# A change to a kernel

A Trainium2 kernel in Tile for eight cores. Each change is traced through the code before it is run; then its result is given, and at the end why.

## The inputs

From the reference program:

~~~python
kernel_name = 'mk_adj_resnorm_d2_adj_r2_ea862b'
~~~

The reference program's inputs, by name, type and shape, before any split over the cores:

~~~text
x: bfloat16 [4096, 256]
adj: bfloat16 [4096, 4096]
L0_gnn_W1: bfloat16 [256, 256]
L0_gnn_b1: bfloat16 [256]
L0_gnn_asrc1: bfloat16 [256]
L0_gnn_adst1: bfloat16 [256]
L0_gnn_W2: bfloat16 [256, 256]
L0_gnn_b2: bfloat16 [256]
L0_gnn_asrc2: bfloat16 [256]
L0_gnn_adst2: bfloat16 [256]
L1_gnn_wq0: bfloat16 [256, 256]
L1_gnn_bq0: bfloat16 [256]
L1_gnn_wk0: bfloat16 [256, 256]
L1_gnn_bk0: bfloat16 [256]
L1_gnn_wv0: bfloat16 [256, 256]
L1_gnn_bv0: bfloat16 [256]
L1_gnn_wres: bfloat16 [256, 256]
L1_gnn_bres: bfloat16 [256]
L1_gnn_wq1: bfloat16 [256, 256]
L1_gnn_bq1: bfloat16 [256]
L1_gnn_wk1: bfloat16 [256, 256]
L1_gnn_bk1: bfloat16 [256]
L1_gnn_wv1: bfloat16 [256, 256]
L1_gnn_bv1: bfloat16 [256]
~~~

## The kernel

This version passes the check below.

~~~python
from contextlib import ExitStack
import concourse.bass as bass
import concourse.tile as tile
from concourse import mybir
BF = mybir.dt.bfloat16
F32 = mybir.dt.float32
ALU = mybir.AluOpType
ACTF = mybir.ActivationFunctionType
AX = mybir.AxisListType
GROUPS = [list(range(8))]
SAFE = 30.0
XW = 272
def input_shard_spec():
    return {"adj": (("core_a", "core_b", "hbm"), None)}
def kernel(tc, ins, outs):
    with ExitStack() as es:
        _body(tc, tc.nc, ins, outs[0], es)
def _weave(fg, bg, per):
    bg = iter(bg)
    for _ in fg:
        for _ in range(per):
            f = next(bg, None)
            if f is not None:
                f()
    for f in bg:
        f()
def _body(tc, nc, ins, out, es):
    V, S, G, T = nc.vector, nc.scalar, nc.gpsimd, nc.tensor
    keep = es.enter_context(tc.sbuf_pool(name="keep", bufs=1))
    work = es.enter_context(tc.sbuf_pool(name="work", bufs=2))
    ps_big = es.enter_context(tc.psum_pool(name="ps_big", bufs=2))
    ps_tp = es.enter_context(tc.psum_pool(name="ps_tp", bufs=2))
    ps_mi = es.enter_context(tc.psum_pool(name="ps_mi", bufs=2))
    def K(shape, dt, name):
        return keep.tile(shape, dt, name=name)
    def tp_tile():
        return ps_tp.tile([128, 1024], BF, name="tp")
    def mi_tile():
        return ps_mi.tile([128, 512], F32, name="mi")
    def big_tile():
        return ps_big.tile([128, 1024], F32, name="big")
    adjT = K([128, 4, 8, 512], BF, "adjT")
    h1a = [K([128, 8, XW], BF, f"h1a{r}") for r in range(4)]
    ssa = K([128, 8, 8], F32, "ssa")
    ident = K([128, 128], BF, "ident")
    ones = K([128, 128], BF, "ones")
    xown = K([128, 4, XW], BF, "xown")
    x1f = K([128, 4, 256], F32, "x1f")
    h1s = K([128, 4, XW], BF, "h1s")
    x1s = K([128, 4, XW], BF, "x1s")
    x1Ts = K([128, 4, 2, 128], BF, "x1Ts")
    epsc = K([128, 4], F32, "epsc")
    V.memset(epsc[:], -0.5)
    pid = nc.sync.partition_id()
    G.memset(ident[:], 0.0)
    G.affine_select(out=ident[:], in_=ident[:], compare_op=ALU.not_equal, fill=1.0, base=0,
                    pattern=[[-1, 128]], channel_multiplier=1)
    G.memset(ones[:], 1.0)
    g_mask = ExitStack()
    gat = g_mask.enter_context(tc.sbuf_pool(name="gat", bufs=1))
    g_x = ExitStack()
    gx = g_x.enter_context(tc.sbuf_pool(name="gx", bufs=1))
    g_st = ExitStack()
    early = g_st.enter_context(tc.sbuf_pool(name="early", bufs=1, side="right"))
    stage = g_st.enter_context(tc.sbuf_pool(name="stage", bufs=3, side="right"))
    defer1 = g_st.enter_context(tc.sbuf_pool(name="defer1", bufs=16, side="right"))
    mask = gat.tile([128, 4, 8, 512], BF, name="mask")
    xall = gx.tile([128, 8, 4, XW], BF, name="xall")
    def load_w(name, pool=keep):
        t = pool.tile([128, 2, 256], BF, name="w_" + name)
        nc.sync.dma_start(out=t[:], in_=ins[name].rearrange("(c p) d -> p c d", p=128))
        return t
    def load_row(name):
        t = K([128, 256], BF, "r_" + name)
        G.memset(t[:], 0.0)
        nc.sync.dma_start(out=t[0:1, :], in_=ins[name][:].unsqueeze(0))
        return t
    def load_bc(name):
        t = early.tile([128, 256], BF, name="bc_" + name)
        nc.sync.dma_start(out=t[:], in_=ins[name][:].partition_broadcast(128))
        return t
    def load_col(name):
        t = K([128, 2], BF, "c_" + name)
        nc.sync.dma_start(out=t[:], in_=ins[name].rearrange("(c p) -> p c", p=128), allow_slow_non_contiguous=True)
        return t
    nc.sync.dma_start(out=xown[:, :, 0:256],
                      in_=ins["x"][bass.ds(pid * 512, 512), :].rearrange("(r p) d -> p r d", p=128))
    G.memset(xown[:, :, 256:XW], 1.0)
    W1 = load_w("L0_gnn_W1")
    a1s, a1d = load_bc("L0_gnn_asrc1"), load_bc("L0_gnn_adst1")
    G.memset(xall[:, :, :, 256:257], 1.0)
    stages = []
    W = {}
    for R in range(8):
        st = stage.tile([128, 4, 512], BF, name="st")
        nc.sync.dma_start(out=st[:], in_=ins["adj"].rearrange("(r p) j -> p r j", p=128)[:, :, R * 512:(R + 1) * 512])
        nc.sync.dma_start(out=xall[:, R, :, 0:256],
                          in_=ins["x"][R * 512:(R + 1) * 512, :].rearrange("(r p) d -> p r d", p=128))
        stages.append(st)
        if R == 0:
            adiag = early.tile([128, 4, 128], BF, name="adiag")
            for r in range(4):
                nc.sync.dma_start(out=adiag[:, r, :],
                                  in_=ins["adj"][r * 128:(r + 1) * 128, bass.ds(pid * 512 + r * 128, 128)])
        if R == 1:
            W2 = load_w("L0_gnn_W2")
            a2s, a2d = load_bc("L0_gnn_asrc2"), load_bc("L0_gnn_adst2")
            b1r, b1c, b2r = load_row("L0_gnn_b1"), load_col("L0_gnn_b1"), load_row("L0_gnn_b2")
        if R == 3:
            wq = [load_w(f"L1_gnn_wq{i}", early) for i in range(2)]
            wk = [load_w(f"L1_gnn_wk{i}", early) for i in range(2)]
            bqc = [load_col(f"L1_gnn_bq{i}") for i in range(2)]
        if R == 4:
            wv = [load_w(f"L1_gnn_wv{i}", early) for i in range(2)]
            wres = load_w("L1_gnn_wres", early)
            bvr = [load_row(f"L1_gnn_bv{i}") for i in range(2)]
            bresr = load_row("L1_gnn_bres")
    def score_vectors(Wm, a_s, a_d, tag):
        wc = K([128, 2, 2], F32, "wc" + tag)
        for c in range(2):
            for k, a in enumerate((a_s, a_d)):
                junk = work.tile([128, 256], F32, name="y4", bufs=4)
                V.scalar_tensor_tensor(out=junk[:], in0=Wm[:, c, :], scalar=1.0, in1=a[:], op0=ALU.mult,
                                       op1=ALU.mult, accum_out=wc[:, c, k:k + 1])
        hi = K([128, 2, 2], BF, "whi" + tag)
        lo = K([128, 2, 2], BF, "wlo" + tag)
        V.tensor_copy(out=hi[:], in_=wc[:])
        V.tensor_tensor(out=lo[:], in0=wc[:], in1=hi[:], op=ALU.subtract)
        rep = K([128, 2, 2, 128], BF, "wrep" + tag)
        for k, t in enumerate((hi, lo)):
            for c in range(2):
                V.tensor_scalar(out=rep[:, k, c, :], in0=ones[:], scalar1=t[:, c, 1:2], scalar2=None, op0=ALU.mult)
        return hi, lo, rep
    def score_cols(hi, lo, xTc, dst):
        ps = mi_tile()
        n = 0
        for c in range(2):
            for t in (hi, lo):
                T.matmul(ps[:, 0:2], xTc(c), t[:, c, :], start=(n == 0), stop=(n == 3))
                n += 1
        V.tensor_copy(out=dst, in_=ps[:, 0:2])
    def tpose(src):
        tp = tp_tile()
        for c in range(2):
            T.transpose(tp[:, c * 128:(c + 1) * 128], src[:, c * 128:(c + 1) * 128], ident[:])
        return tp[:, 0:256].rearrange("p (c r) -> p c r", c=2)
    def ecopy(eng, out, in_):
        if eng is S:
            S.copy(out=out, in_=in_)
        else:
            eng.tensor_copy(out=out, in_=in_)
    def gather(cc, sem, dst, src):
        inc = cc.remote_dma_broadcast_einops(dst, src, remote_sem=sem, repeat="R p f -> S p R f")
        cc.wait_inc(sem, inc, acquire=[dst])
    def flatT(t):
        return t.rearrange("p c i -> p (c i)")
    cc_stack = ExitStack()
    cc = cc_stack.enter_context(tc.collective(
        replica_groups=GROUPS, sems=5, shared_outs=[ssa[:]] + [t[:] for t in h1a]))
    sems = list(cc.sems)
    hi1, lo1, rep1 = score_vectors(W1, a1s, a1d, "1")
    xoT = early.tile([128, 4, 2, 128], BF, name="xoT")
    for r in range(4):
        ecopy(S, xoT[:, r], tpose(xown[:, r, :]))
    sc1 = K([128, 4, 2], F32, "sc1")
    for r in range(4):
        score_cols(hi1, lo1, lambda c: xoT[:, r, c, :], sc1[:, r, :])
    ss_send = K([128, 8], F32, "ss_send")
    V.memset(ss_send[:], 0.0)
    V.tensor_copy(out=ss_send[:, 0:4], in_=sc1[:, :, 0])
    V.tensor_copy(out=ss_send[:, 4:8], in_=sc1[:, :, 1])
    gather(cc, sems[0], ssa[:], ss_send[:])
    adj0 = K([128, 4], F32, "adj0")
    for r in range(4):
        junk = work.tile([128, 256], F32, name="y4", bufs=4)
        V.scalar_tensor_tensor(out=junk[:, 0:128], in0=adiag[:, r, :], scalar=1.0, in1=ident[:], op0=ALU.mult,
                               op1=ALU.mult, accum_out=adj0[:, r:r + 1])
    V.tensor_scalar(out=adj0[:], in0=adj0[:], scalar1=0.0, scalar2=None, op0=ALU.is_equal)
    def gat_factors(sc, xT4, rep, tag):
        ps = mi_tile()
        n = 0
        for c in range(2):
            for k in range(2):
                T.matmul(ps[:], rep[:, k, c, :], xT4[:, :, c, :], start=(n == 0), stop=(n == 3))
                n += 1
        Gt = gat.tile([128, 512], BF, name="G" + tag)
        S.activation(out=Gt[:], in_=ps[:], func=ACTF.Exp, scale=0.8)
        ug = K([128, 3, 4], F32, "ug" + tag)
        S.activation(out=ug[:, 0, :], in_=sc[:, :, 0], func=ACTF.Exp)
        S.activation(out=ug[:, 1, :], in_=sc[:, :, 0], func=ACTF.Exp, scale=0.2)
        S.activation(out=ug[:, 2, :], in_=sc[:, :, 1], func=ACTF.Exp, scale=0.8)
        V.tensor_tensor(out=ug[:, 0, :], in0=ug[:, 0, :], in1=ug[:, 2, :], op=ALU.mult)
        V.tensor_tensor(out=ug[:, 0, :], in0=ug[:, 0, :], in1=ug[:, 1, :], op=ALU.max)
        V.tensor_tensor(out=ug[:, 0, :], in0=ug[:, 0, :], in1=adj0[:], op=ALU.mult)
        Dg = gat.tile([128, 4, 128], BF, name="Dg" + tag)
        for r in range(4):
            V.tensor_scalar(out=Dg[:, r, :], in0=ident[:], scalar1=ug[:, 0, r:r + 1], scalar2=None, op0=ALU.mult)
        return Gt, Dg
    def guard(maxes, tag):
        m = K([128, 1], F32, "gm" + tag)
        V.tensor_reduce(out=m[:], in_=maxes, axis=AX.X, op=ALU.max)
        ok = K([128, 1], BF, "gok" + tag)
        V.tensor_scalar(out=ok[:], in0=m[:], scalar1=SAFE, scalar2=None, op0=ALU.is_le)
        ps = mi_tile()
        T.matmul(ps[:, 0:1], ones[:], ok[:], start=True, stop=True)
        bad = K([128, 1], mybir.dt.int32, "gbad" + tag)
        V.tensor_scalar(out=bad[:], in0=ps[:, 0:1], scalar1=127.5, scalar2=None, op0=ALU.is_lt)
        return nc.values_load(bad[0:1, 0:1], min_val=0, max_val=1)
    def true_max_gat(Z, sc, hl, x_own, x_of, lateP):
        a = work.tile([128, 512], F32, name="slow_a", bufs=1)
        sd = work.tile([128, 3, 4], F32, name="slow_s", bufs=1)
        nm = work.tile([128, 3, 4], F32, name="slow_m", bufs=1)
        V.tensor_copy(out=sd[:, 0, :], in_=sc[:, :, 1])
        V.tensor_scalar(out=sd[:, 1, :], in0=sc[:, :, 1], scalar1=0.2, scalar2=None, op0=ALU.mult)
        V.tensor_tensor(out=sd[:, 2, :], in0=sc[:, :, 0], in1=sc[:, :, 1], op=ALU.add)
        V.scalar_tensor_tensor(out=sd[:, 2, :], in0=sd[:, 2, :], scalar=0.2, in1=sd[:, 2, :], op0=ALU.mult, op1=ALU.max)
        V.tensor_scalar(out=nm[:, 0, :], in0=sd[:, 2, :], scalar1=-1.0, scalar2=None, op0=ALU.mult)
        def steps(use):
            with tc.For_i(0, 8) as R:
                bc = mi_tile()
                for r in range(4):
                    for q in range(2):
                        dg = work.tile([128, 128], BF, name="slow_d", bufs=2)
                        V.tensor_scalar(out=dg[:], in0=ident[:], scalar1=hl[q][:, r, bass.ds(R, 1)], scalar2=None,
                                        op0=ALU.mult)
                        T.matmul(bc[:, r * 128:(r + 1) * 128], ones[:], dg[:], start=(q == 0), stop=(q == 1))
                for rt in range(4):
                    S.activation(out=a[:], in_=bc[:], func=ACTF.Identity, bias=sd[:, 1, rt:rt + 1], scale=0.2)
                    V.scalar_tensor_tensor(out=a[:], in0=bc[:], scalar=sd[:, 0, rt:rt + 1], in1=a[:], op0=ALU.add,
                                           op1=ALU.max)
                    tp = tp_tile()
                    for r in range(4):
                        m = work.tile([128, 128], BF, name="slow_d", bufs=2)
                        V.tensor_copy(out=m[:], in_=mask[:, r, bass.ds(R, 1), rt * 128:(rt + 1) * 128]
                                      .rearrange("p a i -> p (a i)"))
                        T.transpose(tp[:, r * 128:(r + 1) * 128], m[:], ident[:])
                    pen = work.tile([128, 512], BF, name="E", bufs=3)
                    V.tensor_scalar(out=pen[:], in0=tp[:, 0:512], scalar1=-1.0, scalar2=1e30, op0=ALU.add, op1=ALU.mult)
                    V.tensor_tensor(out=a[:], in0=a[:], in1=pen[:], op=ALU.add)
                    use(R, rt)
        def row_max(R, rt):
            V.tensor_reduce(out=nm[:, 1, rt:rt + 1], in_=a[:], axis=AX.X, op=ALU.max, negate=True)
            V.tensor_tensor(out=nm[:, 0, rt:rt + 1], in0=nm[:, 0, rt:rt + 1], in1=nm[:, 1, rt:rt + 1], op=ALU.min)
        steps(row_max)
        V.tensor_tensor(out=nm[:, 2, :], in0=sd[:, 2, :], in1=nm[:, 0, :], op=ALU.add)
        S.activation(out=nm[:, 2, :], in_=nm[:, 2, :], func=ACTF.Exp)
        V.tensor_tensor(out=nm[:, 2, :], in0=nm[:, 2, :], in1=adj0[:], op=ALU.mult)
        for P in lateP:
            V.memset(P[:], 0.0)
        for rt in range(4):
            Zr = Z[rt // 2][:, rt % 2, 0:257]
            if rt >= 2:
                T.matmul(Zr, ident[:], x_own[:, rt, 0:257], start=False, stop=True)
            dg = work.tile([128, 128], BF, name="slow_d", bufs=2)
            V.tensor_scalar(out=dg[:], in0=ident[:], scalar1=nm[:, 2, rt:rt + 1], scalar2=None, op0=ALU.mult)
            T.matmul(Zr, dg[:], x_own[:, rt, 0:257], start=True, stop=False)
        def add_keys(R, rt):
            P = work.tile([128, 512], BF, name="E", bufs=3)
            S.activation(out=P[:], in_=a[:], func=ACTF.Exp, bias=nm[:, 0, rt:rt + 1], scale=1.0)
            tp = tp_tile()
            for r in range(4):
                T.transpose(tp[:, r * 128:(r + 1) * 128], P[:, r * 128:(r + 1) * 128], ident[:])
            PT = work.tile([128, 8, 128], BF, name="PT", bufs=3)
            V.tensor_copy(out=PT[:, 0:4, :], in_=tp[:, 0:512].rearrange("p (k i) -> p k i", k=4))
            for r in range(4):
                T.matmul(Z[rt // 2][:, rt % 2, 0:257], PT[:, r, :], x_of(r, R), start=False, stop=False)
        steps(add_keys)
        for rt in range(2):
            T.matmul(Z[0][:, rt, 0:257], lateP[0][:, 0:128], x_own[:, rt, 0:257], start=False, stop=True)
    def edge_tile(n, Gt, u, v, r, R, pool, bufs=None):
        E = work.tile([128, 512], BF, name="E", bufs=3)
        V.tensor_scalar(out=E[:], in0=Gt[:], scalar1=u, scalar2=v, op0=ALU.mult, op1=ALU.max)
        P = pool.tile([128, 512], BF, name="Pm", **({} if bufs is None else dict(bufs=bufs)))
        eng = G if n % 5 in (1, 3) else V
        eng.tensor_tensor(out=P[:], in0=E[:], in1=mask[:, r, R, :], op=ALU.mult)
        return P
    def edge_mm(Z, P, rts, x, stop):
        for rt in rts:
            T.matmul(Z[rt // 2][:, rt % 2, 0:257], P[:, rt * 128:(rt + 1) * 128], x, start=False, stop=stop)
    G1, Dg1 = gat_factors(sc1, xoT, rep1, "1")
    uv1 = K([128, 2, 8, 4], F32, "uv1")
    S.activation(out=uv1[:, 0], in_=ssa[:, :, 0:4], func=ACTF.Exp)
    S.activation(out=uv1[:, 1], in_=ssa[:, :, 0:4], func=ACTF.Exp, scale=0.2)
    def z_start(Dg, xo):
        Z = [big_tile().rearrange("p (a b) -> p a b", a=2) for _ in range(2)]
        for r in range(4):
            T.matmul(Z[r // 2][:, r % 2, 0:257], Dg[:, r, :], xo[:, r, 0:257], start=True, stop=False)
        return Z
    Z = z_start(Dg1, xown)
    late, lateP = [], []
    gmx1 = K([128, 1], F32, "gmx1")
    V.tensor_reduce(out=gmx1[:], in_=ssa[:], axis=AX.XY, op=ALU.max, apply_absolute_value=True)
    bad1 = guard(gmx1[:], "1")
    def adj_block(R, rr):
        tp = tp_tile().rearrange("p (a i) -> p a i", a=2)
        for k in range(2):
            r = rr * 2 + k
            for rt in range(4):
                T.transpose(tp[:, k, rt * 128:(rt + 1) * 128], stages[R][:, rt, r * 128:(r + 1) * 128], ident[:])
        S.copy(out=adjT[:, rr * 2:rr * 2 + 2, R, :], in_=tp)
        V.tensor_scalar(out=mask[:, rr * 2:rr * 2 + 2, R, :], in0=adjT[:, rr * 2:rr * 2 + 2, R, :], scalar1=0.0,
                        scalar2=None, op0=ALU.not_equal)
    adj_block(0, 0)
    for n in range(32):
        R, r = n // 4, n % 4
        if n % 2 == 0 and n < 30:
            adj_block((n + 2) // 4, (n + 2) % 4 // 2)
        P = edge_tile(n, G1, uv1[:, 0, R, r:r + 1], uv1[:, 1, R, r:r + 1], r, R, defer1)
        x = xall[:, R, r, 0:257]
        if n < 16:
            edge_mm(Z, P, range(4), x, False)
        else:
            edge_mm(Z, P, (0, 1), x, n == 31)
            lateP.append(P)
            late.append(lambda P=P, x=x, n=n: edge_mm(Z, P, (2, 3), x, n == 31))
    def split_scores(src):
        hb = work.tile([128, 8], BF, name="slow_b", bufs=1)
        hl = [work.tile([128, 4, 8], F32, name=f"slow_h{q}", bufs=1) for q in range(2)]
        for r in range(4):
            V.tensor_copy(out=hb[:], in_=src(r))
            V.tensor_copy(out=hl[0][:, r, :], in_=hb[:])
            V.tensor_tensor(out=hl[1][:, r, :], in0=src(r), in1=hl[0][:, r, :], op=ALU.subtract)
        return hl
    with tc.If(bad1):
        true_max_gat(Z, sc1, split_scores(lambda r: ssa[:, :, r]), xown,
                     lambda r, R: xall[:, bass.ds(R, 1), r, 0:257].rearrange("p a d -> p (a d)"), lateP)
    hi2, lo2, rep2 = score_vectors(W2, a2s, a2d, "2")
    def gat_out(Zs, rts, ZTs):
        Zns = []
        for r in rts:
            Zr = Zs[r // 2][:, r % 2, :]
            rl = work.tile([128, 1], F32, name="rl", bufs=4)
            V.reciprocal(out=rl[:], in_=Zr[:, 256:257])
            Zn = work.tile([128, 256], BF, name="Zn4", bufs=4)
            S.activation(out=Zn[:], in_=Zr[:, 0:256], func=ACTF.Copy, scale=rl[:])
            Zns.append(Zn)
        yield
        for Zn in Zns:
            ZT = work.tile([128, 2, 128], BF, name="ZT4", bufs=4)
            ecopy(V, ZT[:], tpose(Zn))
            ZTs.append(ZT)
        yield
    sc2 = K([128, 4, 2], F32, "sc2")
    h1T = K([128, 4, 2, 128], BF, "h1T")
    b1cf = K([128, 2], F32, "b1cf")
    V.tensor_copy(out=b1cf[:], in_=b1c[:])
    G.memset(h1s[:, :, 256:XW], 1.0)
    def epilogue1(rts):
        ZTs = []
        yield from gat_out(Z, rts, ZTs)
        for r, ZT in zip(rts, ZTs):
            ps2 = mi_tile()
            for o in range(2):
                for c in range(2):
                    T.matmul(ps2[:, o * 128:(o + 1) * 128], W1[:, c, o * 128:(o + 1) * 128], ZT[:, c, :],
                             start=(c == 0), stop=(c == 1))
                S.activation(out=h1T[:, r, o, :], in_=ps2[:, o * 128:(o + 1) * 128], func=ACTF.Relu,
                             bias=b1cf[:, o:o + 1])
            yield
        for r, ZT in zip(rts, ZTs):
            ps = mi_tile()
            T.matmul(ps[:, 0:256], ones[:], b1r[:], start=True, stop=False)
            for c in range(2):
                T.matmul(ps[:, 0:256], ZT[:, c, :], W1[:, c, :], start=False, stop=(c == 1))
            V.tensor_scalar(out=h1s[:, r, 0:256], in0=ps[:, 0:256], scalar1=0.0, scalar2=None, op0=ALU.max)
            yield
        for r in rts:
            score_cols(hi2, lo2, lambda c: h1T[:, r, c, :], sc2[:, r, :])
            V.tensor_copy(out=h1s[:, r, 258:259], in_=sc2[:, r, 0:1])
            V.tensor_tensor(out=h1s[:, r, 259:260], in0=sc2[:, r, 0:1], in1=h1s[:, r, 258:259], op=ALU.subtract)
            gather(cc, sems[1 + r], h1a[r][:], h1s[:, r, :])
            yield
    _weave(epilogue1((0, 1)), late, 2)
    A, qb, wvT, bvb = [], [], [], []
    def transposed_w(w, name):
        t = K([128, 2, 256], BF, name)
        tp = tp_tile()
        for ci in range(2):
            for co in range(2):
                T.transpose(tp[:, (ci * 2 + co) * 128:(ci * 2 + co + 1) * 128], w[:, co, ci * 128:(ci + 1) * 128], ident[:])
        S.copy(out=t[:], in_=tp[:, 0:512].rearrange("p (c o) -> p c o", c=2))
        return t
    def prep():
        for i in range(2):
            At = K([128, 2, 256], BF, f"A{i}")
            for c in range(2):
                ps = mi_tile()
                for o in range(2):
                    T.matmul(ps[:, 0:256], wq[i][:, o, c * 128:(c + 1) * 128], wk[i][:, o, :], start=(o == 0),
                             stop=(o == 1))
                S.mul(out=At[:, c, :], in_=ps[:, 0:256], mul=1.0 / 16.0)
            A.append(At)
            q = K([128, 2], F32, f"qb{i}")
            for c in range(2):
                ps = mi_tile()
                for o in range(2):
                    T.matmul(ps[:, 0:1], wk[i][:, o, c * 128:(c + 1) * 128], bqc[i][:, o:o + 1], start=(o == 0),
                             stop=(o == 1))
                S.mul(out=q[:, c:c + 1], in_=ps[:, 0:1], mul=1.0 / 16.0)
            qb.append(q)
            b = K([128, 256], F32, f"bvb{i}")
            ps = mi_tile()
            T.matmul(ps[:, 0:256], ones[:], bvr[i][:], start=True, stop=True)
            S.copy(out=b[:], in_=ps[:, 0:256])
            bvb.append(b)
            wvT.append(transposed_w(wv[i], f"wvT{i}"))
    for _ in epilogue1((2, 3)):
        pass
    prep()
    wresT = transposed_w(wres, "wresT")
    cc_stack.close()
    g_st.close()
    g_x.close()
    x1p = es.enter_context(tc.sbuf_pool(name="x1p", bufs=1, side="right", reuse_waits="tile"))
    x1a = [x1p.tile([128, 8, XW], BF, name=f"x1a{r}") for r in range(4)]
    x1Ta = [x1p.tile([128, 8, 2, 128], BF, name=f"x1Ta{r}") for r in range(4)]
    cc = cc_stack.enter_context(tc.collective(
        replica_groups=GROUPS, sems=8, shared_outs=[t[:] for t in x1a + x1Ta]))
    sems = list(cc.sems)
    g_d2 = ExitStack()
    defer2 = g_d2.enter_context(tc.sbuf_pool(name="defer2", bufs=16, reuse_waits="tile"))
    G2, Dg2 = gat_factors(sc2, h1T, rep2, "2")
    uv2 = K([128, 2, 4, 8], F32, "uv2")
    Z2 = z_start(Dg2, h1s)
    late2, lateP2 = [], []
    gmx2 = K([128, 5], F32, "gmx2")
    V.tensor_reduce(out=gmx2[:, 4:5], in_=sc2[:, :, 1], axis=AX.X, op=ALU.max, apply_absolute_value=True)
    for r in range(4):
        sv = work.tile([128, 8], F32, name="sv")
        V.tensor_tensor(out=sv[:], in0=h1a[r][:, :, 258], in1=h1a[r][:, :, 259], op=ALU.add)
        V.tensor_reduce(out=gmx2[:, r:r + 1], in_=sv[:], axis=AX.X, op=ALU.max, apply_absolute_value=True)
        if r == 3:
            bad2 = guard(gmx2[:], "2")
        S.activation(out=uv2[:, 0, r, :], in_=sv[:], func=ACTF.Exp)
        S.activation(out=uv2[:, 1, r, :], in_=sv[:], func=ACTF.Exp, scale=0.2)
        for R in range(8):
            n = r * 8 + R
            P = edge_tile(n, G2, uv2[:, 0, r, R:R + 1], uv2[:, 1, r, R:R + 1], r, R, defer2)
            x = h1a[r][:, R, 0:257]
            if n < 16:
                edge_mm(Z2, P, range(4), x, False)
            else:
                edge_mm(Z2, P, (0, 1), x, n == 31)
                lateP2.append(P)
                late2.append(lambda P=P, x=x, n=n: edge_mm(Z2, P, (2, 3), x, n == 31))
    with tc.If(bad2):
        hl2 = [work.tile([128, 4, 8], F32, name=f"slow_h{q}", bufs=1) for q in range(2)]
        for r in range(4):
            for q in range(2):
                V.tensor_copy(out=hl2[q][:, r, :], in_=h1a[r][:, :, 258 + q])
        true_max_gat(Z2, sc2, hl2, h1s,
                     lambda r, R: h1a[r][:, bass.ds(R, 1), 0:257].rearrange("p a d -> p (a d)"), lateP2)
    def rstd(rs, mv, n):
        V.tensor_scalar(out=rs[:, 0, 0:n], in0=mv, scalar1=1e-5, scalar2=None, op0=ALU.add)
        G.tensor_tensor(out=rs[:, 1, 0:n], in0=rs[:, 0, 0:n], in1=epsc[:, 0:n], op=ALU.pow)
    def make_q(i, xTr, q):
        ps = mi_tile()
        for o in range(2):
            for c in range(2):
                T.matmul(ps[:, o * 128:(o + 1) * 128], A[i][:, c, o * 128:(o + 1) * 128], xTr[:, c, :],
                         start=(c == 0), stop=(c == 1))
            V.tensor_scalar(out=q[:, o, :], in0=ps[:, o * 128:(o + 1) * 128], scalar1=qb[i][:, o:o + 1],
                            scalar2=None, op0=ALU.add)
    qT0 = K([128, 4, 2, 128], BF, "qT0")
    res = K([128, 4, 256], F32, "res")
    G.memset(x1s[:, :, 256:XW], 1.0)
    def epilogue2(rts):
        ZTs = []
        yield from gat_out(Z2, rts, ZTs)
        ys = []
        mv = work.tile([128, 4, 2], F32, name="bmv")
        for k, (r, ZT) in enumerate(zip(rts, ZTs)):
            ps = mi_tile()
            T.matmul(ps[:, 0:256], ones[:], b2r[:], start=True, stop=False)
            for c in range(2):
                T.matmul(ps[:, 0:256], ZT[:, c, :], W2[:, c, :], start=False, stop=(c == 1))
            y = work.tile([128, 256], F32, name="y4", bufs=4)
            V.scalar_tensor_tensor(out=y[:], in0=ps[:, 0:256], scalar=0.0, in1=xown[:, r, 0:256], op0=ALU.max, op1=ALU.add)
            ys.append(y)
            yield
        for k, y in enumerate(ys):
            st = work.tile([128, 6], F32, name="bst", bufs=4)
            V.bn_stats(out=st[:], in_=y[:])
            V.bn_aggr(out=mv[:, k, :], in_=st[:])
        rs = work.tile([128, 2, 4], F32, name="brs")
        rstd(rs, mv[:, 0:len(rts), 1], len(rts))
        yield
        for k, r in enumerate(rts):
            V.tensor_scalar(out=x1f[:, r, :], in0=ys[k][:], scalar1=mv[:, k, 0:1], scalar2=rs[:, 1, k:k + 1],
                            op0=ALU.subtract, op1=ALU.mult)
            S.copy(out=x1s[:, r, 0:256], in_=x1f[:, r, :])
            yield
        for r in rts:
            ecopy(V, x1Ts[:, r], tpose(x1s[:, r, :]))
            gather(cc, sems[r], x1Ta[r].rearrange("p R c i -> p R (c i)"), flatT(x1Ts[:, r]))
            yield
        for r in rts:
            make_q(0, x1Ts[:, r], qT0[:, r])
            yield
        for r in rts:
            gather(cc, sems[4 + r], x1a[r][:], x1s[:, r, :])
            ps = mi_tile()
            T.matmul(ps[:, 0:256], ones[:], bresr[:], start=True, stop=False)
            for c in range(2):
                T.matmul(ps[:, 0:256], x1Ts[:, r, c, :], wresT[:, c, :], start=False, stop=(c == 1))
            S.copy(out=res[:, r, :], in_=ps[:, 0:256])
            yield
    _weave(epilogue2((0, 1)), late2, 1)
    fin2 = epilogue2((2, 3))
    for _ in fin2:
        pass
    cc_stack.close()
    g_d2.close()
    g_mask.close()
    att = es.enter_context(tc.sbuf_pool(name="att", bufs=1, reuse_waits="tile"))
    x2a = h1a
    x2Ta = [att.tile([128, 8, 2, 128], BF, name=f"x2Ta{r}") for r in range(4)]
    x2s = att.tile([128, 4, XW], BF, name="x2s")
    x2f = att.tile([128, 4, 256], F32, name="x2f")
    x2Ts = att.tile([128, 4, 2, 128], BF, name="x2Ts")
    qT1 = att.tile([128, 4, 2, 128], BF, name="qT1")
    outs_s = att.tile([128, 4, 256], BF, name="outs_s")
    G.memset(x2s[:, :, 256:XW], 1.0)
    cc = cc_stack.enter_context(tc.collective(
        replica_groups=GROUPS, sems=8, shared_outs=[t[:] for t in x2a + x2Ta]))
    sems = list(cc.sems)
    LAYERS = ((qT0, x1Ta, x1a), (qT1, x2Ta, x2a))
    Ps, stats, Zps = {}, {}, {}
    def scores(i, rt, r):
        qT, xT, _ = LAYERS[i]
        if (i, rt) not in Ps:
            Ps[i, rt] = att.tile([128, 4, 1024], BF, name="P", bufs=4)
            stats[i, rt] = work.tile([128, 2, 4], F32, name="stat", bufs=4)
        P, st = Ps[i, rt], stats[i, rt]
        ps = big_tile()
        for h in range(2):
            for c in range(2):
                T.matmul(ps[:, h * 512:(h + 1) * 512], qT[:, rt, c, :], xT[r][:, h * 4:(h + 1) * 4, c, :],
                         start=(c == 0), stop=(c == 1))
        V.tensor_reduce(out=st[:, 0, r:r + 1], in_=ps[:], axis=AX.X, op=ALU.max, negate=True)
        S.activation(out=P[:, r, :], in_=ps[:], func=ACTF.Exp, bias=st[:, 0, r:r + 1], scale=1.0,
                     accum_out=st[:, 1, r:r + 1])
    def normalise(i, rt):
        P, st = Ps[i, rt], stats[i, rt]
        nm = work.tile([128, 8], F32, name="nm", bufs=4)
        V.tensor_reduce(out=nm[:, 0:1], in_=st[:, 0, :], axis=AX.X, op=ALU.min)
        S.activation(out=nm[:, 1:5], in_=st[:, 0, :], func=ACTF.Exp, bias=nm[:, 0:1], scale=-1.0)
        junk = work.tile([128, 4], F32, name="junk4")
        V.scalar_tensor_tensor(out=junk[:], in0=nm[:, 1:5], scalar=1.0, in1=st[:, 1, :], op0=ALU.mult, op1=ALU.mult,
                               accum_out=nm[:, 5:6])
        V.reciprocal(out=nm[:, 6:7], in_=nm[:, 5:6])
        f = work.tile([128, 4], F32, name="fac", bufs=4)
        V.tensor_scalar(out=f[:], in0=nm[:, 1:5], scalar1=nm[:, 6:7], scalar2=None, op0=ALU.mult)
        for r in range(4):
            if r == 0:
                V.tensor_scalar(out=P[:, r, :], in0=P[:, r, :], scalar1=f[:, r:r + 1], scalar2=None, op0=ALU.mult)
            else:
                G.tensor_scalar(out=P[:, r, :], in0=P[:, r, :], scalar1=f[:, r:r + 1], scalar2=1.0, op0=ALU.mult,
                                op1=ALU.mult)
    PTs = {}
    def turn(i, rt, r):
        tp = tp_tile()
        for R in range(8):
            T.transpose(tp[:, R * 128:(R + 1) * 128], Ps[i, rt][:, r, R * 128:(R + 1) * 128], ident[:])
        PT = work.tile([128, 8, 128], BF, name="PT", bufs=3)
        V.tensor_tensor(out=PT[:], in0=tp.rearrange("p (R i) -> p R i", R=8),
                        in1=adjT[:, r, :, rt * 128:(rt + 1) * 128], op=ALU.add)
        PTs[i, rt, r] = PT
    def mix(i, rt, r):
        xa = LAYERS[i][2]
        if r == 0:
            Zps[i, rt] = mi_tile()
        PT = PTs.pop((i, rt, r))
        for R in range(8):
            T.matmul(Zps[i, rt][:, 0:257], PT[:, R, :], xa[r][:, R, 0:257], start=(r == 0 and R == 0),
                     stop=(r == 3 and R == 7))
    def finish(i, rt):
        Zp = Zps.pop((i, rt))
        Zn = work.tile([128, 256], BF, name="Zn4", bufs=4)
        S.copy(out=Zn[:], in_=Zp[:, 0:256])
        cnt = work.tile([128, 1], F32, name="cnt")
        V.tensor_copy(out=cnt[:], in_=Zp[:, 256:257])
        yield
        ZT = work.tile([128, 2, 128], BF, name="ZT4", bufs=4)
        ecopy(S, ZT[:], tpose(Zn))
        yield
        ps = mi_tile()
        for c in range(2):
            T.matmul(ps[:, 0:256], ZT[:, c, :], wvT[i][:, c, :], start=(c == 0), stop=(c == 1))
        y = work.tile([128, 256], F32, name="y4", bufs=4)
        V.scalar_tensor_tensor(out=y[:], in0=bvb[i][:], scalar=cnt[:], in1=ps[:, 0:256], op0=ALU.mult, op1=ALU.add)
        if i == 0:
            V.scalar_tensor_tensor(out=x2f[:, rt, :], in0=y[:], scalar=0.0, in1=res[:, rt, :], op0=ALU.max, op1=ALU.add)
            S.copy(out=x2s[:, rt, 0:256], in_=x2f[:, rt, :])
            yield
            ecopy(S, x2Ts[:, rt], tpose(x2s[:, rt, :]))
            gather(cc, sems[rt], x2Ta[rt].rearrange("p R c i -> p R (c i)"), flatT(x2Ts[:, rt]))
            gather(cc, sems[4 + rt], x2a[rt][:], x2s[:, rt, :])
            yield
            make_q(1, x2Ts[:, rt], qT1[:, rt])
            V.tensor_tensor(out=x2f[:, rt, :], in0=x2f[:, rt, :], in1=x1f[:, rt, :], op=ALU.add)
            yield
        else:
            x3 = work.tile([128, 256], F32, name="y4", bufs=4)
            V.scalar_tensor_tensor(out=x3[:], in0=y[:], scalar=0.0, in1=x2f[:, rt, :], op0=ALU.max, op1=ALU.add)
            st = work.tile([128, 6], F32, name="bst", bufs=4)
            mv = work.tile([128, 2], F32, name="bmv1")
            V.bn_stats(out=st[:], in_=x3[:])
            V.bn_aggr(out=mv[:], in_=st[:])
            rs = work.tile([128, 2, 4], F32, name="brs")
            rstd(rs, mv[:, 1:2], 1)
            V.tensor_scalar(out=outs_s[:, rt, :], in0=x3[:], scalar1=mv[:, 0:1], scalar2=rs[:, 1, 0:1],
                            op0=ALU.subtract, op1=ALU.mult)
            yield
            inc = cc.remote_dma_broadcast_einops(x1a[rt][:, :, 0:256], outs_s[:, rt, :], remote_sem=sems[rt],
                                                 repeat="R p f -> S p R f")
            cc.wait_inc(sems[rt], inc, acquire=[x1a[rt][:]])
            nc.sync.dma_start(out=out.rearrange("(R r p) d -> r p R d", r=4, p=128)[rt], in_=x1a[rt][:, :, 0:256])
            yield
    for i in range(2):
        if i == 1:
            cc_stack.close()
            cc = cc_stack.enter_context(tc.collective(
                replica_groups=GROUPS, sems=4, shared_outs=[t[:] for t in x1a]))
            sems = list(cc.sems)
        if i == 0:
            order = [(0, 0), (0, 1), (1, 0), (1, 1), (0, 2), (1, 2), (0, 3), (1, 3)]
        else:
            order = [(0, 0), (0, 1), (0, 2), (1, 0), (1, 1), (1, 2), (2, 0), (2, 1), (2, 2), (0, 3), (1, 3), (2, 3)]
        order += [(rt, r) for rt in range(4) for r in range(4) if (rt, r) not in order]
        done = 0
        first = 8 if i == 0 else 10
        def emit_s():
            nonlocal done
            if done < 16:
                rt, r = order[done]
                scores(i, rt, r)
                done += 1
                if all((rt, q) in order[:done] for q in range(4)):
                    normalise(i, rt)
        for _ in range(first):
            emit_s()
        fins = []
        def step():
            if fins and next(fins[0], 0) == 0:
                fins.pop(0)
        for u in range(17):
            emit_s()
            if u < 16:
                turn(i, u // 4, u % 4)
                step()
            if u > 0:
                mix(i, (u - 1) // 4, (u - 1) % 4)
                if u % 4 == 0:
                    fins.append(finish(i, u // 4 - 1))
                step()
        while fins:
            step()
    cc_stack.close()
~~~

## The check

Each version is built for the chip and then run in the instruction-level simulator with its race detector on. The run must end, and the outputs must be finite and agree with the reference within bounds. A version can fail by a data race, a semaphore race, a deadlock, NaN or inf, wrong values, a read of memory that it has not written, or a refusal by the build. The simulator fills memory that was never written with NaN and refuses most reads of bytes that still belong to an earlier tile. Tile gives a tile its slot at its first write; tiles of one tag take their slots in the order in which the code first writes them, while other ready work may be reordered; a deadlock over slots is found when the kernel is built.

## Change 1, to the kernel above

~~~diff
--- before.py
+++ after.py
@@ -41,10 +41,10 @@
         return ps_big.tile([128, 1024], F32, name="big")
     adjT = K([128, 4, 8, 512], BF, "adjT")
     h1a = [K([128, 8, XW], BF, f"h1a{r}") for r in range(4)]
-    ssa = K([128, 8, 8], F32, "ssa")
     ident = K([128, 128], BF, "ident")
     ones = K([128, 128], BF, "ones")
-    xown = K([128, 4, XW], BF, "xown")
+    xown = K([128, 4, 256], BF, "xown")
+    h0s = K([128, 4, XW], BF, "h0s")
     x1f = K([128, 4, 256], F32, "x1f")
     h1s = K([128, 4, XW], BF, "h1s")
     x1s = K([128, 4, XW], BF, "x1s")
@@ -65,7 +65,7 @@
     stage = g_st.enter_context(tc.sbuf_pool(name="stage", bufs=3, side="right"))
     defer1 = g_st.enter_context(tc.sbuf_pool(name="defer1", bufs=16, side="right"))
     mask = gat.tile([128, 4, 8, 512], BF, name="mask")
-    xall = gx.tile([128, 8, 4, XW], BF, name="xall")
+    h0a = [gx.tile([128, 8, XW], BF, name=f"h0a{r}") for r in range(4)]
     def load_w(name, pool=keep):
         t = pool.tile([128, 2, 256], BF, name="w_" + name)
         nc.sync.dma_start(out=t[:], in_=ins[name].rearrange("(c p) d -> p c d", p=128))
@@ -79,66 +79,66 @@
         t = early.tile([128, 256], BF, name="bc_" + name)
         nc.sync.dma_start(out=t[:], in_=ins[name][:].partition_broadcast(128))
         return t
+    def load_wx(name):
+        t = early.tile([128, 2, 258], BF, name="wx_" + name)
+        nc.sync.dma_start(out=t[:, :, 0:256], in_=ins[name].rearrange("(c p) d -> p c d", p=128))
+        return t
     def load_col(name):
         t = K([128, 2], BF, "c_" + name)
         nc.sync.dma_start(out=t[:], in_=ins[name].rearrange("(c p) -> p c", p=128), allow_slow_non_contiguous=True)
         return t
-    nc.sync.dma_start(out=xown[:, :, 0:256],
-                      in_=ins["x"][bass.ds(pid * 512, 512), :].rearrange("(r p) d -> p r d", p=128))
-    G.memset(xown[:, :, 256:XW], 1.0)
-    W1 = load_w("L0_gnn_W1")
-    a1s, a1d = load_bc("L0_gnn_asrc1"), load_bc("L0_gnn_adst1")
-    G.memset(xall[:, :, :, 256:257], 1.0)
+    nc.sync.dma_start(out=xown[:], in_=ins["x"][bass.ds(pid * 512, 512), :].rearrange("(r p) d -> p r d", p=128))
+    W1 = load_wx("L0_gnn_W1")
+    a1s, a1d, b1b = load_bc("L0_gnn_asrc1"), load_bc("L0_gnn_adst1"), load_bc("L0_gnn_b1")
     stages = []
-    W = {}
     for R in range(8):
         st = stage.tile([128, 4, 512], BF, name="st")
         nc.sync.dma_start(out=st[:], in_=ins["adj"].rearrange("(r p) j -> p r j", p=128)[:, :, R * 512:(R + 1) * 512])
-        nc.sync.dma_start(out=xall[:, R, :, 0:256],
-                          in_=ins["x"][R * 512:(R + 1) * 512, :].rearrange("(r p) d -> p r d", p=128))
         stages.append(st)
         if R == 0:
             adiag = early.tile([128, 4, 128], BF, name="adiag")
             for r in range(4):
                 nc.sync.dma_start(out=adiag[:, r, :],
                                   in_=ins["adj"][r * 128:(r + 1) * 128, bass.ds(pid * 512 + r * 128, 128)])
-        if R == 1:
-            W2 = load_w("L0_gnn_W2")
-            a2s, a2d = load_bc("L0_gnn_asrc2"), load_bc("L0_gnn_adst2")
-            b1r, b1c, b2r = load_row("L0_gnn_b1"), load_col("L0_gnn_b1"), load_row("L0_gnn_b2")
-        if R == 3:
-            wq = [load_w(f"L1_gnn_wq{i}", early) for i in range(2)]
-            wk = [load_w(f"L1_gnn_wk{i}", early) for i in range(2)]
-            bqc = [load_col(f"L1_gnn_bq{i}") for i in range(2)]
-        if R == 4:
-            wv = [load_w(f"L1_gnn_wv{i}", early) for i in range(2)]
-            wres = load_w("L1_gnn_wres", early)
-            bvr = [load_row(f"L1_gnn_bv{i}") for i in range(2)]
-            bresr = load_row("L1_gnn_bres")
+    W2 = load_wx("L0_gnn_W2")
+    a2s, a2d, b2b = load_bc("L0_gnn_asrc2"), load_bc("L0_gnn_adst2"), load_bc("L0_gnn_b2")
+    wq = [load_w(f"L1_gnn_wq{i}", early) for i in range(2)]
+    wk = [load_w(f"L1_gnn_wk{i}", early) for i in range(2)]
+    bqc = [load_col(f"L1_gnn_bq{i}") for i in range(2)]
+    wv = [load_w(f"L1_gnn_wv{i}", early) for i in range(2)]
+    wres = load_w("L1_gnn_wres", early)
+    bvr = [load_row(f"L1_gnn_bv{i}") for i in range(2)]
+    bresr = load_row("L1_gnn_bres")
     def score_vectors(Wm, a_s, a_d, tag):
         wc = K([128, 2, 2], F32, "wc" + tag)
         for c in range(2):
             for k, a in enumerate((a_s, a_d)):
                 junk = work.tile([128, 256], F32, name="y4", bufs=4)
-                V.scalar_tensor_tensor(out=junk[:], in0=Wm[:, c, :], scalar=1.0, in1=a[:], op0=ALU.mult,
+                V.scalar_tensor_tensor(out=junk[:], in0=Wm[:, c, 0:256], scalar=1.0, in1=a[:], op0=ALU.mult,
                                        op1=ALU.mult, accum_out=wc[:, c, k:k + 1])
-        hi = K([128, 2, 2], BF, "whi" + tag)
+        wh = K([128, 2, 2], F32, "wh" + tag)
+        wl = K([128, 2, 2], F32, "wl" + tag)
         lo = K([128, 2, 2], BF, "wlo" + tag)
-        V.tensor_copy(out=hi[:], in_=wc[:])
-        V.tensor_tensor(out=lo[:], in0=wc[:], in1=hi[:], op=ALU.subtract)
+        V.tensor_copy(out=Wm[:, :, 256:258], in_=wc[:])
+        V.tensor_tensor(out=lo[:], in0=wc[:], in1=Wm[:, :, 256:258], op=ALU.subtract)
+        V.tensor_copy(out=wh[:], in_=Wm[:, :, 256:258])
+        V.tensor_copy(out=wl[:], in_=lo[:])
         rep = K([128, 2, 2, 128], BF, "wrep" + tag)
-        for k, t in enumerate((hi, lo)):
+        for k in range(2):
             for c in range(2):
-                V.tensor_scalar(out=rep[:, k, c, :], in0=ones[:], scalar1=t[:, c, 1:2], scalar2=None, op0=ALU.mult)
-        return hi, lo, rep
-    def score_cols(hi, lo, xTc, dst):
+                V.tensor_scalar(out=rep[:, k, c, :], in0=ones[:], scalar1=(wh if k == 0 else wl)[:, c, 1:2],
+                                scalar2=None, op0=ALU.mult)
+        return lo, rep
+    def linear(Wm, lo, bb, xT, hs):
         ps = mi_tile()
-        n = 0
         for c in range(2):
-            for t in (hi, lo):
-                T.matmul(ps[:, 0:2], xTc(c), t[:, c, :], start=(n == 0), stop=(n == 3))
-                n += 1
-        V.tensor_copy(out=dst, in_=ps[:, 0:2])
+            T.matmul(ps[:, 0:258], xT[:, c, :], Wm[:, c, :], start=(c == 0), stop=False)
+        for c in range(2):
+            T.matmul(ps[:, 256:258], xT[:, c, :], lo[:, c, :], start=False, stop=(c == 1))
+        V.tensor_tensor(out=hs[:, 0:256], in0=ps[:, 0:256], in1=bb[:], op=ALU.add)
+        V.tensor_copy(out=scores_of(hs), in_=ps[:, 256:258])
+    def scores_of(rows):
+        return rows[..., 258:262].bitcast(F32)
     def tpose(src):
         tp = tp_tile()
         for c in range(2):
@@ -156,27 +156,23 @@
         return t.rearrange("p c i -> p (c i)")
     cc_stack = ExitStack()
     cc = cc_stack.enter_context(tc.collective(
-        replica_groups=GROUPS, sems=5, shared_outs=[ssa[:]] + [t[:] for t in h1a]))
+        replica_groups=GROUPS, sems=8, shared_outs=[t[:] for t in h0a + h1a]))
     sems = list(cc.sems)
-    hi1, lo1, rep1 = score_vectors(W1, a1s, a1d, "1")
+    lo1, rep1 = score_vectors(W1, a1s, a1d, "1")
+    G.memset(h0s[:, :, 256:XW], 1.0)
     xoT = early.tile([128, 4, 2, 128], BF, name="xoT")
     for r in range(4):
-        ecopy(S, xoT[:, r], tpose(xown[:, r, :]))
-    sc1 = K([128, 4, 2], F32, "sc1")
+        ecopy(S if r % 2 else V, xoT[:, r], tpose(xown[:, r, :]))
     for r in range(4):
-        score_cols(hi1, lo1, lambda c: xoT[:, r, c, :], sc1[:, r, :])
-    ss_send = K([128, 8], F32, "ss_send")
-    V.memset(ss_send[:], 0.0)
-    V.tensor_copy(out=ss_send[:, 0:4], in_=sc1[:, :, 0])
-    V.tensor_copy(out=ss_send[:, 4:8], in_=sc1[:, :, 1])
-    gather(cc, sems[0], ssa[:], ss_send[:])
+        linear(W1, lo1, b1b, xoT[:, r], h0s[:, r, :])
+        gather(cc, sems[r], h0a[r][:], h0s[:, r, :])
     adj0 = K([128, 4], F32, "adj0")
     for r in range(4):
         junk = work.tile([128, 256], F32, name="y4", bufs=4)
         V.scalar_tensor_tensor(out=junk[:, 0:128], in0=adiag[:, r, :], scalar=1.0, in1=ident[:], op0=ALU.mult,
                                op1=ALU.mult, accum_out=adj0[:, r:r + 1])
     V.tensor_scalar(out=adj0[:], in0=adj0[:], scalar1=0.0, scalar2=None, op0=ALU.is_equal)
-    def gat_factors(sc, xT4, rep, tag):
+    def gat_g(xT4, rep, tag):
         ps = mi_tile()
         n = 0
         for c in range(2):
@@ -185,6 +181,8 @@
                 n += 1
         Gt = gat.tile([128, 512], BF, name="G" + tag)
         S.activation(out=Gt[:], in_=ps[:], func=ACTF.Exp, scale=0.8)
+        return Gt
+    def gat_diag(sc, tag):
         ug = K([128, 3, 4], F32, "ug" + tag)
         S.activation(out=ug[:, 0, :], in_=sc[:, :, 0], func=ACTF.Exp)
         S.activation(out=ug[:, 1, :], in_=sc[:, :, 0], func=ACTF.Exp, scale=0.2)
@@ -195,7 +193,12 @@
         Dg = gat.tile([128, 4, 128], BF, name="Dg" + tag)
         for r in range(4):
             V.tensor_scalar(out=Dg[:, r, :], in0=ident[:], scalar1=ug[:, 0, r:r + 1], scalar2=None, op0=ALU.mult)
-        return Gt, Dg
+        return Dg
+    def key_factors(uv, gmx, ha, r):
+        s = scores_of(ha[r])
+        S.activation(out=uv[:, 0, r, :], in_=s[:, :, 0], func=ACTF.Exp)
+        S.activation(out=uv[:, 1, r, :], in_=s[:, :, 0], func=ACTF.Exp, scale=0.2)
+        V.tensor_reduce(out=gmx[:, r:r + 1], in_=s, axis=AX.XY, op=ALU.max, apply_absolute_value=True)
     def guard(maxes, tag):
         m = K([128, 1], F32, "gm" + tag)
         V.tensor_reduce(out=m[:], in_=maxes, axis=AX.X, op=ALU.max)
@@ -277,19 +280,20 @@
     def edge_mm(Z, P, rts, x, stop):
         for rt in rts:
             T.matmul(Z[rt // 2][:, rt % 2, 0:257], P[:, rt * 128:(rt + 1) * 128], x, start=False, stop=stop)
-    G1, Dg1 = gat_factors(sc1, xoT, rep1, "1")
-    uv1 = K([128, 2, 8, 4], F32, "uv1")
-    S.activation(out=uv1[:, 0], in_=ssa[:, :, 0:4], func=ACTF.Exp)
-    S.activation(out=uv1[:, 1], in_=ssa[:, :, 0:4], func=ACTF.Exp, scale=0.2)
+    sc1, sc2 = scores_of(h0s), scores_of(h1s)
+    G1 = gat_g(xoT, rep1, "1")
+    Dg1 = gat_diag(sc1, "1")
+    uv1 = K([128, 2, 4, 8], F32, "uv1")
+    gmx1 = K([128, 4], F32, "gmx1")
+    for r in range(4):
+        key_factors(uv1, gmx1, h0a, r)
     def z_start(Dg, xo):
         Z = [big_tile().rearrange("p (a b) -> p a b", a=2) for _ in range(2)]
         for r in range(4):
             T.matmul(Z[r // 2][:, r % 2, 0:257], Dg[:, r, :], xo[:, r, 0:257], start=True, stop=False)
         return Z
-    Z = z_start(Dg1, xown)
+    Z = z_start(Dg1, h0s)
     late, lateP = [], []
-    gmx1 = K([128, 1], F32, "gmx1")
-    V.tensor_reduce(out=gmx1[:], in_=ssa[:], axis=AX.XY, op=ALU.max, apply_absolute_value=True)
     bad1 = guard(gmx1[:], "1")
     def adj_block(R, rr):
         tp = tp_tile().rearrange("p (a i) -> p a i", a=2)
@@ -305,8 +309,8 @@
         R, r = n // 4, n % 4
         if n % 2 == 0 and n < 30:
             adj_block((n + 2) // 4, (n + 2) % 4 // 2)
-        P = edge_tile(n, G1, uv1[:, 0, R, r:r + 1], uv1[:, 1, R, r:r + 1], r, R, defer1)
-        x = xall[:, R, r, 0:257]
+        P = edge_tile(n, G1, uv1[:, 0, r, R:R + 1], uv1[:, 1, r, R:R + 1], r, R, defer1)
+        x = h0a[r][:, R, 0:257]
         if n < 16:
             edge_mm(Z, P, range(4), x, False)
         else:
@@ -322,53 +326,27 @@
             V.tensor_tensor(out=hl[1][:, r, :], in0=src(r), in1=hl[0][:, r, :], op=ALU.subtract)
         return hl
     with tc.If(bad1):
-        true_max_gat(Z, sc1, split_scores(lambda r: ssa[:, :, r]), xown,
-                     lambda r, R: xall[:, bass.ds(R, 1), r, 0:257].rearrange("p a d -> p (a d)"), lateP)
-    hi2, lo2, rep2 = score_vectors(W2, a2s, a2d, "2")
-    def gat_out(Zs, rts, ZTs):
-        Zns = []
+        true_max_gat(Z, sc1, split_scores(lambda r: scores_of(h0a[r])[:, :, 0]), h0s,
+                     lambda r, R: h0a[r][:, bass.ds(R, 1), 0:257].rearrange("p a d -> p (a d)"), lateP)
+    lo2, rep2 = score_vectors(W2, a2s, a2d, "2")
+    h1T = K([128, 4, 2, 128], BF, "h1T")
+    G.memset(h1s[:, :, 256:XW], 1.0)
+    def epilogue1(rts):
+        hs = []
         for r in rts:
-            Zr = Zs[r // 2][:, r % 2, :]
+            Zr = Z[r // 2][:, r % 2, :]
             rl = work.tile([128, 1], F32, name="rl", bufs=4)
             V.reciprocal(out=rl[:], in_=Zr[:, 256:257])
-            Zn = work.tile([128, 256], BF, name="Zn4", bufs=4)
-            S.activation(out=Zn[:], in_=Zr[:, 0:256], func=ACTF.Copy, scale=rl[:])
-            Zns.append(Zn)
+            h = work.tile([128, 256], BF, name="Zn4", bufs=4)
+            S.activation(out=h[:], in_=Zr[:, 0:256], func=ACTF.Relu, scale=rl[:])
+            hs.append(h)
         yield
-        for Zn in Zns:
-            ZT = work.tile([128, 2, 128], BF, name="ZT4", bufs=4)
-            ecopy(V, ZT[:], tpose(Zn))
-            ZTs.append(ZT)
+        for r, h in zip(rts, hs):
+            ecopy(V, h1T[:, r], tpose(h))
         yield
-    sc2 = K([128, 4, 2], F32, "sc2")
-    h1T = K([128, 4, 2, 128], BF, "h1T")
-    b1cf = K([128, 2], F32, "b1cf")
-    V.tensor_copy(out=b1cf[:], in_=b1c[:])
-    G.memset(h1s[:, :, 256:XW], 1.0)
-    def epilogue1(rts):
-        ZTs = []
-        yield from gat_out(Z, rts, ZTs)
-        for r, ZT in zip(rts, ZTs):
-            ps2 = mi_tile()
-            for o in range(2):
-                for c in range(2):
-                    T.matmul(ps2[:, o * 128:(o + 1) * 128], W1[:, c, o * 128:(o + 1) * 128], ZT[:, c, :],
-                             start=(c == 0), stop=(c == 1))
-                S.activation(out=h1T[:, r, o, :], in_=ps2[:, o * 128:(o + 1) * 128], func=ACTF.Relu,
-                             bias=b1cf[:, o:o + 1])
-            yield
-        for r, ZT in zip(rts, ZTs):
-            ps = mi_tile()
-            T.matmul(ps[:, 0:256], ones[:], b1r[:], start=True, stop=False)
-            for c in range(2):
-                T.matmul(ps[:, 0:256], ZT[:, c, :], W1[:, c, :], start=False, stop=(c == 1))
-            V.tensor_scalar(out=h1s[:, r, 0:256], in0=ps[:, 0:256], scalar1=0.0, scalar2=None, op0=ALU.max)
-            yield
         for r in rts:
-            score_cols(hi2, lo2, lambda c: h1T[:, r, c, :], sc2[:, r, :])
-            V.tensor_copy(out=h1s[:, r, 258:259], in_=sc2[:, r, 0:1])
-            V.tensor_tensor(out=h1s[:, r, 259:260], in0=sc2[:, r, 0:1], in1=h1s[:, r, 258:259], op=ALU.subtract)
-            gather(cc, sems[1 + r], h1a[r][:], h1s[:, r, :])
+            linear(W2, lo2, b2b, h1T[:, r], h1s[:, r, :])
+            gather(cc, sems[4 + r], h1a[r][:], h1s[:, r, :])
             yield
     _weave(epilogue1((0, 1)), late, 2)
     A, qb, wvT, bvb = [], [], [], []
@@ -419,20 +397,16 @@
     sems = list(cc.sems)
     g_d2 = ExitStack()
     defer2 = g_d2.enter_context(tc.sbuf_pool(name="defer2", bufs=16, reuse_waits="tile"))
-    G2, Dg2 = gat_factors(sc2, h1T, rep2, "2")
+    G2 = gat_g(h1T, rep2, "2")
+    Dg2 = gat_diag(sc2, "2")
     uv2 = K([128, 2, 4, 8], F32, "uv2")
     Z2 = z_start(Dg2, h1s)
     late2, lateP2 = [], []
-    gmx2 = K([128, 5], F32, "gmx2")
-    V.tensor_reduce(out=gmx2[:, 4:5], in_=sc2[:, :, 1], axis=AX.X, op=ALU.max, apply_absolute_value=True)
+    gmx2 = K([128, 4], F32, "gmx2")
     for r in range(4):
-        sv = work.tile([128, 8], F32, name="sv")
-        V.tensor_tensor(out=sv[:], in0=h1a[r][:, :, 258], in1=h1a[r][:, :, 259], op=ALU.add)
-        V.tensor_reduce(out=gmx2[:, r:r + 1], in_=sv[:], axis=AX.X, op=ALU.max, apply_absolute_value=True)
+        key_factors(uv2, gmx2, h1a, r)
         if r == 3:
             bad2 = guard(gmx2[:], "2")
-        S.activation(out=uv2[:, 0, r, :], in_=sv[:], func=ACTF.Exp)
-        S.activation(out=uv2[:, 1, r, :], in_=sv[:], func=ACTF.Exp, scale=0.2)
         for R in range(8):
             n = r * 8 + R
             P = edge_tile(n, G2, uv2[:, 0, r, R:R + 1], uv2[:, 1, r, R:R + 1], r, R, defer2)
@@ -444,11 +418,7 @@
                 lateP2.append(P)
                 late2.append(lambda P=P, x=x, n=n: edge_mm(Z2, P, (2, 3), x, n == 31))
     with tc.If(bad2):
-        hl2 = [work.tile([128, 4, 8], F32, name=f"slow_h{q}", bufs=1) for q in range(2)]
-        for r in range(4):
-            for q in range(2):
-                V.tensor_copy(out=hl2[q][:, r, :], in_=h1a[r][:, :, 258 + q])
-        true_max_gat(Z2, sc2, hl2, h1s,
+        true_max_gat(Z2, sc2, split_scores(lambda r: scores_of(h1a[r])[:, :, 0]), h1s,
                      lambda r, R: h1a[r][:, bass.ds(R, 1), 0:257].rearrange("p a d -> p (a d)"), lateP2)
     def rstd(rs, mv, n):
         V.tensor_scalar(out=rs[:, 0, 0:n], in0=mv, scalar1=1e-5, scalar2=None, op0=ALU.add)
@@ -465,19 +435,18 @@
     res = K([128, 4, 256], F32, "res")
     G.memset(x1s[:, :, 256:XW], 1.0)
     def epilogue2(rts):
-        ZTs = []
-        yield from gat_out(Z2, rts, ZTs)
         ys = []
         mv = work.tile([128, 4, 2], F32, name="bmv")
-        for k, (r, ZT) in enumerate(zip(rts, ZTs)):
-            ps = mi_tile()
-            T.matmul(ps[:, 0:256], ones[:], b2r[:], start=True, stop=False)
-            for c in range(2):
-                T.matmul(ps[:, 0:256], ZT[:, c, :], W2[:, c, :], start=False, stop=(c == 1))
+        for r in rts:
+            Zr = Z2[r // 2][:, r % 2, :]
+            rl = work.tile([128, 1], F32, name="rl", bufs=4)
+            V.reciprocal(out=rl[:], in_=Zr[:, 256:257])
             y = work.tile([128, 256], F32, name="y4", bufs=4)
-            V.scalar_tensor_tensor(out=y[:], in0=ps[:, 0:256], scalar=0.0, in1=xown[:, r, 0:256], op0=ALU.max, op1=ALU.add)
+            S.activation(out=y[:], in_=Zr[:, 0:256], func=ACTF.Relu, scale=rl[:])
             ys.append(y)
-            yield
+        yield
+        for r, y in zip(rts, ys):
+            V.tensor_tensor(out=y[:], in0=y[:], in1=xown[:, r, :], op=ALU.add)
         for k, y in enumerate(ys):
             st = work.tile([128, 6], F32, name="bst", bufs=4)
             V.bn_stats(out=st[:], in_=y[:])
~~~

### Trace

1. Hunks in order.
 - Tiles: `ssa` goes; `xown` shrinks to [128,4,256]; `h0s` [128,4,272] is new.
 - `xall` becomes four `h0a{r}` [128,8,272] in `gx`.
 - Loads: `load_wx` puts W1 and W2 into [128,2,258] `early` tiles; `b1b` and `b2b` are broadcast; row and column biases go; loads move after the stage loop.
 - `score_vectors` writes columns 256:258 of W; `linear` and `scores_of` replace `score_cols`.
 - First collective: 8 semaphores, `h0a + h1a`; four new gathers.
 - `gat_factors` splits into `gat_g` and `gat_diag`; `key_factors` is new; `uv1` is [128,2,4,8].
 - Edge loop 1 reads `h0a[r][:, R, 0:257]`.
 - Both epilogues drop the matmul after aggregation; `gat_out` goes; layer 2 takes scores from `h1a`.

2. Algebra. Before, the output was relu((Σαx)W1 + b1). Now `linear` stores xW1 + b1, and the ones column gives Σ of the unnormalised weights. `rl` scales the row, so Σα = 1 and the bias returns once. The diagonal enters through `z_start(Dg1, h0s)` over the same transformed rows. Relu with a positive per-row scale matches the old result. Layer 2 had relu(Z2·W2 + b2) + x; now `h1s` = h1·W2 + b2, then Relu, then `in1=xown[:, r, :]`. Values agree, apart from one bf16 rounding that moves from the aggregate to the rows.

3. Do scores pick up the bias? `V.tensor_tensor(out=hs[:, 0:256], ... in1=bb[:])` touches columns 0:256 only; `V.tensor_copy(out=scores_of(hs), in_=ps[:, 256:258])` takes raw sums. Source and destination columns come from k = 0 and 1, as before. No bias enters.

4. PSUM in `linear`. Trip c=0 has start=True over 258 columns, 1032 bytes, inside one 2048-byte bank. c=1 adds. The two `lo` matmuls use start=False on columns 256:258, whose bits are set, so they add. The Trainium skill's PSUM page says that a matmul without first_mm accumulates where the bit is set, and that last_mm has no observable effect. Columns 0:256 therefore hold full sums although their last matmul had stop=False. The `ps` reads wait through tile dependencies.

5. Bitcast geometry. 258 × 2 = 516 bytes, a multiple of 4; the row pitch is 544, also a multiple of 4. Four bf16 become two fp32: `scores_of(h0s)` is [128,4,2] and `scores_of(h0a[r])` is [128,8,2]. The SBUF page asks for starts at a multiple of the element size; that holds for each r and R.

6. Is every byte of `h0s` written before it is sent? `G.memset(h0s[:, :, 256:XW], 1.0)` fills 256..271; `linear` fills 0..255 and overwrites 258..261. Column 256 stays 1.0, which the 257-wide operand needs. The gather reads row r after those writes. For r=0..3 the rows are disjoint, and nothing rewrites `h0s`. `h1s` follows the same pattern.

7. Could the fp32 bits be damaged in transit? The gather moves bf16 elements without a dtype change, so bytes are copied. A low half of an fp32 can look like a bf16 NaN. No arithmetic reads 258..261 as bf16: matmuls stop at 257, and `key_factors` and `split_scores` read through the fp32 view. Whether the simulator tests a DMA payload for finiteness is not in the printed lines; this remains a residual risk.

8. Weights. `load_wx` writes columns 0:256; `V.tensor_copy(out=Wm[:, :, 256:258], in_=wc[:])` writes the rest before `linear` reads `Wm[:, c, :]`. `wh` and `wl` are fp32 [P,1] scalars. W1, W2, b1b and b2b live in `early`, closed by `g_st.close()` after both runs of `epilogue1`. `epilogue2` reads none of them. `rep2` and `lo2` are in `keep`.

9. Semaphores. Layer 1 uses `sems[0..3]`, layer 2 `sems[4 + r]` up to 7, from `sems=8`. Each has one gather and one wait with its own `inc`, so two transfers never share a count. Shapes match `repeat="R p f -> S p R f"` with [128,8,272] and [128,272].

10. Reuse of `h0a`. Each gather is acquired before the edge loop. Layer 1 matmuls read `h0a` until `late` finishes; then the collective closes, then `g_x.close()`. `defer2` has `reuse_waits="tile"`, so its 16 KiB waits for those readers. No later remote write targets `h0a`.

11. Indices. n=0: R=0, r=0, `uv1[:, 0, 0, 0:1]`. n=17: R=4, r=1, `uv1[:, 0, 1, 4:5]`. n=31: R=7, r=3. `key_factors` writes `uv[:, k, r, :]` with 8 entries over R, the same order. `guard` reduces all four `gmx` columns, each over both score columns.

12. Slots. `Pm` has 16 slots: n=16 takes the slot of n=0, whose four matmuls are issued at once; n=16..31 fill all 16 until `late` runs. `epilogue1((0, 1))` now yields 4 times, so 8 closures are woven, and `for f in bg` runs the other 8 before rows 2 and 3 are read. For layer 2, yields are 1+1+2+2+2+2 = 10, so 10 are woven and 6 follow. No new tile is needed by a closure. `Zn4` holds two per call out of four, `y4` two out of four. `stage` order is unchanged. No cycle appears.

13. Engine rules. `key_factors` and the in-place add on `y` read SBUF on ScalarE and VectorE. `linear` has one PSUM input per VectorE instruction. The reciprocal and Relu read PSUM, both legal. GpSimd touches `h0s` in SBUF only.

14. Space. `early` grows by two 1032-byte weights and two 512-byte biases, 3088 bytes; `keep` gains `h0s` 2176 and loses about 3.5 KB of weights, rows and scores. The first-phase sum is near 205,000 bytes: keep 85,400, work 21,200, gat 36,864, gx 17,408, right side 44,048. The usable limit is about 212,800, leaving about 7,500.

15. Slow path. `split_scores(lambda r: scores_of(h1a[r])[:, :, 0])` gives [128,8] fp32; `hl` tags and shapes match those of layer 1. `sc[:, :, 1]` is a view of `h0s` or `h1s`, already written. `x_own` is `h0s`, consistent with `x_of`.

16. Forecast: no certain fault was found. The riskiest new access is the fp32 score pair inside the bf16 rows; `rows[..., 258:262].bitcast(F32)` closes it by alignment and by every reader's use of that view. The finiteness question in step 7 keeps some doubt. A pass is expected.

Verdict before the run: it passes the check (chance of passing: 82 in 100).

### Result

The version produced NaN or inf.

~~~text
concourse.bass_interp.WorkerFailure: Worker process crashed during simulation: 2 (exit code 1), 7 (exit code 1), 8 (exit code 1)
Worker 2 raised bass_rust.NonfiniteError: h0s_117 has 2 nan elements, 0.005744485294117647%
(The other workers' errors are in this exception's `raised`, and on stderr.)
~~~

## Why change 1 failed

Another version passed the same check. Against the failing version:

~~~diff
--- before.py
+++ after.py
@@ -150,7 +150,9 @@
         else:
             eng.tensor_copy(out=out, in_=in_)
     def gather(cc, sem, dst, src):
-        inc = cc.remote_dma_broadcast_einops(dst, src, remote_sem=sem, repeat="R p f -> S p R f")
+        i32 = mybir.dt.int32
+        inc = cc.remote_dma_broadcast_einops(dst.bitcast(i32), src.bitcast(i32), remote_sem=sem,
+                                             repeat="R p f -> S p R f")
         cc.wait_inc(sem, inc, acquire=[dst])
     def flatT(t):
         return t.rearrange("p c i -> p (c i)")
~~~

The deciding rule follows from the message and the repair together: the checker tests the elements that an access reads under the dtype of that access, and raises `NonfiniteError` on NaN patterns, though no arithmetic uses them. `h0s` is declared `BF`, but `scores_of` puts two fp32 scores into columns 258 to 261 through `rows[..., 258:262].bitcast(F32)`. Each fp32 fills two bf16 slots. The low one holds the lower 16 mantissa bits, which are effectively arbitrary. If its eight exponent bits are all ones and its mantissa is not zero, it reads as a bf16 NaN.

Each slice has 128 × 2 = 256 low halves, and about 1 in 256 is such a pattern, so about one NaN is expected per slice. The message gives 2 at 0.005744485%, so 34,816 elements = 128 × 272: exactly one `h0s[:, r, :]`. The message does not name the access, but only `gather(cc, sems[r], h0a[r][:], h0s[:, r, :])` covers all 272 columns of a single slice: the matmuls read 257 columns, and the score readers use the fp32 view.

`dst.bitcast(i32), src.bitcast(i32)` sends the same bytes as integers, which have no NaN. The `h1s` gathers carry the same score layout and are covered too. The repair removes the objection and changes no data.

On a chip only the checker objects: a copy without a cast moves bytes (the Trainium skill's DMA page calls the default op memcpy), matmuls stop at column 257, and scores are read as fp32.

The trace in hindsight. Step 7 found the place but did not settle it. It says "A low half of an fp32 can look like a bf16 NaN", but tests only arithmetic readers and leaves the transfer's own read as "a residual risk". The check lists NaN or inf as a failure without excepting a copy, so the open question should have weighed against a pass.

The printed code gave the number it never formed: 256 low halves per slice, at about 1 in 256, over four slices on eight cores, make a NaN almost certain. The removed lines also showed the contrast. The old code wrote the score as a bf16 value into `h1s[:, r, 258:259]` and its remainder into `259:260`, so every element sent was an ordinary bf16 number, and layer 1 sent `ss_send` as fp32.

Step 16 repeats the error by saying that "every reader's use of that view" closes the access, although `gather` reads the slice as bf16. On recount, the slot, yield and space figures of steps 12 and 14 hold, and no second fault was named.

To carry over. When a change packs fp32 bits into a bf16 tile, check the dtype of every access that covers those columns, DMA sources included. Estimate how often a low half has a NaN pattern before dismissing it.
